# A change to a kernel

A Trainium2 kernel in raw Bass. Each change is traced through the code before it is run; then its result is given, and at the end why.

## The inputs

The reference program's inputs, by name, type and shape:

~~~text
x: float32 [2500, 256]
src: int32 [40000]
dst: int32 [40000]
edge_type_8: int32 [40000]
L0_gnn_W1: float32 [8, 256, 256]
L0_gnn_self_w1: float32 [256, 256]
L0_gnn_b1: float32 [256]
L0_gnn_W2: float32 [8, 256, 256]
L0_gnn_self_w2: float32 [256, 256]
L0_gnn_b2: float32 [256]
L0_ffn_gate_w: float32 [256, 8]
L0_ffn_gate_b: float32 [8]
L0_ffn_w1: float32 [8, 256, 1024]
L0_ffn_b1: float32 [8, 1024]
L0_ffn_w2: float32 [8, 1024, 256]
L0_ffn_b2: float32 [8, 256]
~~~

## The kernel

This version passes the check below. Parts that the changes do not touch are left out, as marked.

~~~python
from contextlib import ExitStack
import numpy as np
import concourse.bass as bass
from concourse import mybir
F32 = mybir.dt.float32
I32 = mybir.dt.int32
U32 = mybir.dt.uint32
ALU = mybir.AluOpType
ACT = mybir.ActivationFunctionType
AX = mybir.AxisListType
N, D, R, E = 2500, 256, 8, 40000
P = 125
NK = N // P
H = D // 128
TERMS = R + 1
CHUNKS = E // P
GROUP_CHUNKS = 16
GROUPS = CHUNKS // GROUP_CHUNKS
WIN = 16
KEYS = R * WIN
GROUP_WIN = 152
WINDOW_PASSES = -(-N // WIN)
NPAD = ((WINDOW_PASSES - 1) * WIN + GROUP_WIN + 127) // 128 * 128
EDGE_TILE, EDGE_TILES = 80, 4
RING = 16
HOTS = 8
OFFSETS = 8
SUMS = 4
STAGE = 8
STAGES = GROUP_CHUNKS // STAGE
SPAN = GROUP_WIN * R * H
SUMMED_CREDIT = RING + 1
ADDED_CREDIT = SUMMED_CREDIT + 1
W_STEPS = R * H * H
SELF_BLOCKS = 5
SELF_COLS = N // SELF_BLOCKS
EPS = 1e-5
EXPERTS, FF = 8, 1024
FT = FF // 128
CAP = -(-5 * N // (4 * EXPERTS))
SLOT_TILE, SLOT_TILES = 98, 4
SLOTS = SLOT_TILE * SLOT_TILES
assert RING == GROUP_CHUNKS and CAP <= SLOTS and GROUPS % 2 == 0 and RING % STAGE == 0 and GROUP_CHUNKS % RING == 0
B2_AT = EXPERTS * FT
GNN_AT = B2_AT + EXPERTS * H
BIASES = GNN_AT + 2 * H
NO_ROW = 8192
FLT_MAX = 3.4028234663852886e38
NAN_INF_TO = 10000.0
def w_steps_after(u):
    first, slots = 1, GROUP_CHUNKS - 3
    done = lambda v: min(W_STEPS, max(0, (v - first) * W_STEPS // slots))
    return range(done(u), done(u + 1))
def build(nc, io, out):
    with ExitStack() as ctx:
        def sb(name, shape, dt=F32):
            return ctx.enter_context(nc.sbuf_tensor(name, shape, dt))
        def sem(name):
            return ctx.enter_context(nc.semaphore(name))
        table = [nc.dram_tensor(f"table{l}", (N, D), F32, kind="Internal").ap() for l in range(2)]
        disp = nc.dram_tensor("dispatched", (EXPERTS * SLOTS, 2 * D), F32, kind="Internal").ap()
        slot_map = nc.dram_tensor("slot_map", (EXPERTS * SLOTS, 2), U32, kind="Internal").ap()
        rows = sb("rows", [P, NK, 2, D])
        f_rows, x_rows = rows[:, :, 0, :], rows[:, :, 1, :]
        cols = [sb(f"cols{i}", [128, H, NPAD]) for i in range(2)]
        accum = sb("accum", [128, 2 * SPAN])
        weights = [sb(f"weights{l}", [128, H, TERMS, D]) for l in range(2)]
        ring = sb("ring", [P, RING, D])
        hot = sb("hot", [P, HOTS, KEYS])
        ring_flat = ring[:, :, :].rearrange("p q d -> p (q d)")
        edges_i = ring_flat[:EDGE_TILE, 0:1500].bitcast(I32).rearrange("q (j t e) -> q j t e", j=3, t=EDGE_TILES)
        edges_f = ring_flat[:EDGE_TILE, 1500:3000].rearrange("q (j t e) -> q j t e", j=3, t=EDGE_TILES)
        edges_t = sb("edges_t", [P, 3, CHUNKS + GROUP_CHUNKS])
        spans = sb("spans", [EDGE_TILE, 2, EDGE_TILES])
        low, spread, place_in_group = (ring_flat[0:1, 3000 + i * CHUNKS:3000 + (i + 1) * CHUNKS] for i in range(3))
        first_start = sb("first_start", [1, CHUNKS])[:, :]
        flag = sb("flag", [1, 16])
        start_row = sb("start_row", [1, CHUNKS])
        off_f = sb("off_f", [1, CHUNKS])
        off_i = sb("off_i", [1, CHUNKS], I32)
        base_i = sb("base_i", [1, GROUPS], I32)
        passes_i = sb("passes_i", [1, 1], I32)
        key = sb("key", [P, CHUNKS + HOTS])
# ... lines 84 to 118 left out
        def slot_tiles(flat, at):
            return flat[:SLOT_TILE, at:at + SLOT_TILES * D].rearrange("p (j d) -> p j d", j=SLOT_TILES)
# ... lines 121 to 127 left out
        bank = [ctx.enter_context(nc.psum_tensor(f"bank{i}", [128, 512], F32)) for i in range(8)]
        chunk_sum = [bank[4 + i][:, 0:H * KEYS].rearrange("p (h k) -> p h k", h=H) for i in range(SUMS)]
        edges_in, gate_in, bias_in = sem("edges_in"), sem("gate_in"), sem("bias_in")
        x_in = [sem(f"x_in{i}") for i in range(4)]
        weights_in = [sem("weights_in0"), sem("weights_in1")]
        consts = sem("consts")
        dve_consts = sem("dve_consts")
# ... lines 135 to 146 left out
        L = []
        for l in range(2):
            s = lambda name: sem(f"{name}_{l}")
            L.append(dict(
                table_in=s("table_in"), rows_out=s("rows_out"), starts=s("starts"), starts_wide=s("starts_wide"),
                keyed=s("keyed"), staged=s("staged"), slot=[s(f"slot{q}") for q in range(RING)],
                hot=s("hot"), summed=s("summed"), added=s("added"), zeroed=s("zeroed"), w_done=s("w_done"),
                w_added=s("w_added"), self_done=s("self_done"), self_out=s("self_out"), cols_in=s("cols_in"),
                complete=s("complete"), relu=s("relu"), back=s("back"), back_a=s("back_a"), back_v=s("back_v"),
                claimed=s("claimed")))
        logits_done, scores_ready, exps_ready = sem("logits_done"), sem("scores_ready"), sem("exps_ready")
        totals_ready, before_ready = sem("totals_ready"), sem("before_ready")
        slots_ready, info_ready = sem("slots_ready"), sem("info_ready")
        pair = lambda name: [sem(f"{name}0"), sem(f"{name}1")]
        ew1_in, ew2_in, slot_rows_in, slot_res_in, info_in = map(
            pair, ("ew1_in", "ew2_in", "slot_rows_in", "slot_res_in", "info_in"))
        slots_turned, slot_cols_v, slot_cols_a = sem("slots_turned"), sem("slot_cols_v"), sem("slot_cols_a")
        mid_done, mid_a, mid_v = sem("mid_done"), sem("mid_a"), sem("mid_v")
        y_done, y_cols_in = sem("y_done"), sem("y_cols_in")
        y_turned, y_scaled, y_range, y_result, y_sent = (
            sem("y_turned"), sem("y_scaled"), sem("y_range"), sem("y_result"), pair("y_sent"))
        def passes_of(eng):
            eng.wait_ge(passes_ready, 1)
            return eng.value_load(passes_i[0:1, 0:1], min_val=1, max_val=WINDOW_PASSES)
        def strided_cols(buf, h, k0, nk):
            return buf[:, h, 0:N].rearrange("c (p k) -> c k p", k=NK)[:, k0:k0 + nk, :]
        block = ctx.enter_context(nc.Block())
        @block.sync
        def _(sp):
            x_v = io["x"].rearrange("(p k) d -> p k d", k=NK)
            for i in range(4):
                sp.dma_start(x_rows[:, 5 * i:5 * i + 5, :], x_v[:, 5 * i:5 * i + 5, :]).then_inc(x_in[i], 16)
            sp.dma_start(bias_rows[0:B2_AT, :], io["L0_ffn_b1"].rearrange("e (t c) -> (e t) c", c=128))\
              .then_inc(bias_in, 16)
            sp.dma_start(bias_rows[B2_AT:GNN_AT, :], io["L0_ffn_b2"].rearrange("e (h c) -> (e h) c", c=128))\
              .then_inc(bias_in, 16)
            for l in range(2):
                at = GNN_AT + H * l
                sp.dma_start(bias_rows[at:at + H, :], io[f"L0_gnn_b{l + 1}"].rearrange("(h c) -> h c", c=128))\
                  .then_inc(bias_in, 16)
            def load_weights(l):
                for h in range(H):
                    sp.dma_start(weights[l][:, h, 0:R, :],
                                 io[f"L0_gnn_W{l + 1}"][:, h * 128:h * 128 + 128, :].rearrange("r c o -> c r o"))\
                      .then_inc(weights_in[l], 16)
                    sp.dma_start(weights[l][:, h, R, :], io[f"L0_gnn_self_w{l + 1}"][h * 128:h * 128 + 128, :])\
                      .then_inc(weights_in[l], 16)
            t_v = table[0].rearrange("(p k) d -> p k d", k=NK)
            for i in range(5):
# ... lines 196 to 216 left out
            def load_w1(e, v):
                sp.dma_start(ew1[v], io["L0_ffn_w1"][bass.ds(e, 1), :, :].rearrange("a (h c) f -> c (a h) f", c=128))\
                  .then_inc(ew1_in[v], 16)
            def load_w2(e, v):
                sp.dma_start(ew2[v], io["L0_ffn_w2"][bass.ds(e, 1), :, :].rearrange("a (t c) d -> c (a t) d", c=128))\
                  .then_inc(ew2_in[v], 16)
            def slot_part(e, part):
                return disp[bass.ds(e * SLOTS, SLOTS), part * D:(part + 1) * D].rearrange(
                    "(p j) d -> p j d", j=SLOT_TILES)
            def load_info(e, v):
                sp.dma_start(slot_info[v][:, :, :], slot_map[bass.ds(e * SLOTS, SLOTS), :].rearrange(
                    "(p j) w -> p j w", j=SLOT_TILES)).then_inc(info_in[v], 16)
# ... lines 229 to 256 left out
        def _(pool):
# ... lines 258 to 275 left out
            def normalise(nth):
                pool.wait_ge(norm_ready, nth)
                for k in range(3, NK, 4):
                    pool.tensor_scalar(f_rows[:, k, :], x_rows[:, k, :], ln[:, 0, k:k + 1], ln[:, 4, k:k + 1],
                                       ALU.subtract, ALU.mult).then_inc(rows_ready_p, 1)
            normalise(1)
            for l in range(2):
                S = L[l]
                passes = passes_of(pool)
                with pool.Fori(0, passes) as k:
                    with pool.Fori(0, GROUPS) as g:
                        for u in range(GROUP_CHUNKS):
                            q = u % RING
                            if u % STAGE == 0:
                                pool.wait_ge(S["staged"], k * (GROUPS * STAGES) + g * STAGES + (u // STAGE + 1))
                                pool.wait_ge(S["summed"],
                                             k * CHUNKS + g * GROUP_CHUNKS + (u + STAGE + SUMMED_CREDIT - RING))
                                pool.sem_inc(S["claimed"], 1)
                                pool.wait_ge(S["table_in"], 5 * 16)
                            pool.indirect_dma_start(
                                ring[:, q, :], None, table[l],
                                bass.IndirectOffsetOnAxis(ap=stage[:, u // STAGE, u % STAGE:u % STAGE + 1], axis=0),
                            ).then_inc(S["slot"][q], 16)
            normalise(2)
            def to_slots(dest, source, done):
                for k in range(NK):
                    pool.indirect_dma_start(
                        dest, bass.IndirectOffsetOnAxis(ap=slot_to[:, k:k + 1], axis=0), source(k), None,
                        bounds_check=EXPERTS * SLOTS - 1, oob_is_err=False).then_inc(done, 16)
            pool.wait_ge(disp_zero, (2 * EXPERTS + 1) * 16)
            pool.wait_ge(slots_ready, 1)
# ... lines 307 to 309 left out
            for k in range(NK):
                pool.indirect_dma_start(
                    out, bass.IndirectOffsetOnAxis(ap=token_over[:, k:k + 1], axis=0), x_rows[:, k, :], None,
                    bounds_check=N - 1, oob_is_err=False).then_inc(over_out, 16)
            def send(half, v):
                e = half * 2 + v
# ... lines 316 to 323 left out
                for j in range(SLOT_TILES):
                    pool.indirect_dma_start(
                        out, bass.IndirectOffsetOnAxis(ap=slot_info[v][:, j, 0:1], axis=0), y_out[v][:, j, :], None,
                        bounds_check=N - 1, oob_is_err=False).then_inc(y_sent[v], 16)
            with pool.Fori(0, EXPERTS // 2) as half:
                for v in range(2):
# ... lines 330 to 334 left out
        def _(act):
            for j, name in enumerate(("dst", "edge_type_8", "src")):
                act.dma_start(edges_i[:, j, :, :],
                              io[name].rearrange("(t q e) -> q t e", q=EDGE_TILE, e=P)).then_inc(edges_in, 16)
            act.wait_ge(edges_in, 3 * 16)
            for j in range(3):
                nc.scalar.activation(edges_f[:, j], edges_i[:, j], ACT.Copy).then_inc(edges_as_f, 1)
            act.wait_ge(edges_turned, 3)
            nc.scalar.activation(edges_t[:, 0, 0:CHUNKS], bank[4][:P, 0:CHUNKS], ACT.Copy).then_inc(edges_copied, 1)
            nc.scalar.activation(edges_t[:, 1, 0:CHUNKS], bank[5][:P, 0:CHUNKS], ACT.Copy, scale=float(WIN), bias=1.0)\
                .then_inc(edges_copied, 1)
            nc.scalar.activation(edges_t[:, 2, CHUNKS:], bank[6][:P, 0:GROUP_CHUNKS], ACT.Copy)
            nc.scalar.activation(edges_t[:, 2, 0:CHUNKS], bank[6][:P, 0:CHUNKS], ACT.Copy).then_inc(edges_copied, 1)
            act.drain()
            def stage_indices(l, c, s):
                nc.scalar.activation(stage[:, s, :], edges_t[:, 2, bass.ds(c, STAGE)], ACT.Copy)\
                    .then_inc(L[l]["staged"], 1)
            def clear_accum(l, odd):
                nc.scalar.activation(
                    accum[:, bass.ds(odd * SPAN, SPAN)].rearrange("c (a b) -> c a b", b=GROUP_WIN),
                    zeros[:, None, 0:GROUP_WIN].to_broadcast([128, R * H, GROUP_WIN]), ACT.Copy)\
                    .then_inc(L[l]["zeroed"], 1)
            for s in range(STAGES):
                stage_indices(0, s * STAGE, s)
            act.wait_ge(consts, 1)
            clear_accum(0, 0)
            act.wait_ge(bias_turned, 1)
            nc.scalar.activation(bias_cols[:, :], bank[3][:, 0:BIASES], ACT.Copy)\
                .then_inc(bias_copied, 1)
            act.wait_ge(var_ready, 1)
            nc.scalar.activation(ln[:, 3, :], ln[:, 2, :], ACT.Sqrt).then_inc(std_ready, 1)
            def turned_out(first, count, per, dest):
                for i in range(count):
                    act.wait_ge(turned, first + i + 1)
                    nc.scalar.activation(dest(i), bank[4 + (first + i) % 4][:, 0:4 * per]
                                         .rearrange("c (k p) -> c k p", k=4), ACT.Copy).then_inc(turned_used, 1)
            def dest_cols(buf):
                return lambda i: strided_cols(buf, i % H, 4 * (i // H), 4)
            turned_out(0, 5 * H, P, dest_cols(cols[0]))
            for l in range(2):
                S = L[l]
                act.wait_ge(bias_copied, 1)
                at = GNN_AT + H * l
                for i in range(SELF_BLOCKS * H):
                    b, h = i // H, i % H
                    act.wait_ge(S["self_done"], i + 1)
                    nc.scalar.activation(cols[1 - l][:, h, b * SELF_COLS:(b + 1) * SELF_COLS],
                                         bank[4 + i % 4][:, 0:SELF_COLS], ACT.Identity,
                                         bias=bias_cols[:, at + h:at + h + 1]).then_inc(S["self_out"], 1)
                passes = passes_of(act)
                with act.Fori(0, passes) as k:
                    with act.Fori(0, GROUPS) as g:
                        for s in range(STAGES):
                            act.wait_ge(S["slot"][(s + 1) * STAGE - 1], k * (GROUPS * 16) + g * 16 + 16)
                            stage_indices(l, g * GROUP_CHUNKS + (GROUP_CHUNKS + s * STAGE), s)
                        act.wait_ge(S["w_done"], k * (GROUPS * H) + g * H + 2 * H)
                        clear_accum(l, (g + 1) % 2)
                if l == 0:
                    for i in range(0, NK // 2, 2):
                        act.wait_ge(S["back"], i + 1)
                        nc.scalar.activation(f_rows[:, 2 * i:2 * i + 2, :],
                                             bank[4 + i % 4][:P, :].rearrange("p (k d) -> p k d", k=2), ACT.Relu)\
                            .then_inc(S["back_a"], 1)
                    for s in range(STAGES):
                        stage_indices(1, s * STAGE, s)
                    clear_accum(1, 0)
                    act.wait_ge(S["back"], NK // 2)
                    nc.scalar.activation(cols[1][:, 1, 0:N], cols[1][:, 1, 0:N], ACT.Relu).then_inc(S["relu"], 1)
            act.drain().then_inc(clears_done, 1)
            act.wait_ge(var_ready, 2)
            nc.scalar.activation(ln[:, 3, :], ln[:, 2, :], ACT.Sqrt).then_inc(std_ready, 1)
            turned_out(5 * H, 5 * H, P, dest_cols(cols[1]))
            act.wait_ge(scores_ready, 1)
            nc.scalar.activation(lg[:, 1], lg[:, 0], ACT.Exp).then_inc(exps_ready, 1)
            def expert(half, v, first):
                e = half * 2 + v
                act.wait_ge(slots_turned, e * H + 2)
                nc.scalar.activation(slot_cols[v][:, 1, :], bank[5][:, 0:SLOTS], ACT.Copy).then_inc(slot_cols_a, 1)
                for t in range(0, FT, 2):
                    act.wait_ge(mid_done, e * FT + (t + 1))
                    nc.scalar.activation(hmid[v][:, t, :], bank[0][:, 0:SLOTS], ACT.Relu,
                                         bias=bias_cols[:, bass.ds(e * FT + t, 1)]).then_inc(mid_a, 1)
                if not first:
                    scale(half - (1 - v), 1 - v)
                for h in range(H):
                    act.wait_ge(y_done, e * H + (h + 1))
                    nc.scalar.activation(y_cols[v][:, h, :], bank[6 + h][:, 0:SLOTS], ACT.Identity,
                                         bias=bias_cols[:, bass.ds(B2_AT + e * H + h, 1)]).then_inc(y_cols_in, 1)
            def scale(half, v):
                e = half * 2 + v
                act.wait_ge(info_in[v], half * 16 + 16)
                for j in range(SLOT_TILES):
                    act.wait_ge(y_turned, e * 2 + (j // 2 + 1))
                    nc.scalar.activation(y_raw[v][:, j, :], bank[2 + j // 2][:SLOT_TILE, j % 2 * D:(j % 2 + 1) * D],
                                         ACT.Copy, scale=slot_info[v][:, j, 1:2].bitcast(F32)).then_inc(y_scaled, 1)
            expert(0, 0, True)
            expert(0, 1, False)
            with act.Fori(1, EXPERTS // 2) as half:
# ... lines 433 to 436 left out
        def _(pe):
            pe.wait_ge(consts, 1)
            for j in range(3):
                pe.wait_ge(edges_as_f, j + 1)
                for t in range(EDGE_TILES):
                    last = nc.tensor.transpose(bank[4 + j][:P, t * EDGE_TILE:(t + 1) * EDGE_TILE], edges_f[:, j, t, :],
                                               ident[0:EDGE_TILE, 0:EDGE_TILE])
                last.then_inc(edges_turned, 1)
            pe.wait_ge(spans_done, 1)
            for m in range(2):
                for t in range(EDGE_TILES):
                    last = nc.tensor.matmul(bank[m][0:1, t * EDGE_TILE:(t + 1) * EDGE_TILE], spans[:, m, t:t + 1],
                                            ident[0:EDGE_TILE, 0:EDGE_TILE], start=True, stop=True)
            last.then_inc(spans_turned, 1)
            pe.wait_ge(bias_in, 4 * 16)
            nc.tensor.transpose(bank[3][:, 0:BIASES], bias_rows[:, :], ident[0:BIASES, 0:BIASES])\
                .then_inc(bias_turned, 1)
            def turn_rows(first, rows, ready):
                for i in range(5 * H):
                    k0, h, n = 4 * (i // H), i % H, first + i
                    pe.wait_ge(rows_ready, ready * (NK // 4 * 3) + k0 // 4 * 3 + 3)
                    pe.wait_ge(rows_ready_p, ready * (NK // 4) + k0 // 4 + 1)
                    if i >= 4:
                        pe.wait_ge(turned_used, n - 3)
                    for j in range(4):
                        last = nc.tensor.transpose(bank[4 + n % 4][:, j * P:(j + 1) * P],
                                                   rows[:, k0 + j, h * 128:(h + 1) * 128], ident[0:P, 0:P])
                    last.then_inc(turned, 1)
            pe.wait_ge(edges_copied, 3)
            turn_rows(0, f_rows, 0)
            for l in range(2):
                S = L[l]
                pe.sem_inc(S["summed"], SUMMED_CREDIT)
                pe.sem_inc(S["w_done"], 2 * H)
                feats = cols[l]
                if l == 0:
                    pe.wait_ge(turned_used, 5 * H)
                else:
                    pe.wait_ge(L[0]["relu"], 2)
                    pe.wait_ge(L[0]["back_a"], 5)
                    pe.wait_ge(L[0]["back_v"], 5)
                pe.wait_ge(weights_in[l], 2 * H * 16)
                for i in range(SELF_BLOCKS * H):
                    b, ho = i // H, i % H
                    if i >= 4:
                        pe.wait_ge(S["self_out"], i - 3)
                    for h in range(H):
                        last = nc.tensor.matmul(bank[4 + i % 4][:, 0:SELF_COLS],
                                                weights[l][:, h, R, ho * 128:(ho + 1) * 128],
                                                feats[:, h, b * SELF_COLS:(b + 1) * SELF_COLS],
                                                start=(h == 0), stop=(h == H - 1))
                    last.then_inc(S["self_done"], 1)
                pe.wait_ge(S["self_out"], SELF_BLOCKS * H)
                def weight_step(k, g, w):
                    ho, r, h = w // (R * H), w % (R * H) // H, w % H
                    if w == 0:
                        pe.wait_ge(S["added"], k * CHUNKS + g * GROUP_CHUNKS + ADDED_CREDIT)
                    if r == h == 0:
                        pe.wait_ge(S["w_added"], k * (GROUPS * H) + (g - 1) * H + (ho + 1))
                    at = ((g - 1) % 2) * SPAN + (h * R + r) * GROUP_WIN
                    ins = nc.tensor.matmul(bank[2 + ho][:, 0:GROUP_WIN], weights[l][:, h, r, ho * 128:(ho + 1) * 128],
                                           accum[:, bass.ds(at, GROUP_WIN)],
                                           start=(r == h == 0), stop=(w % (R * H) == R * H - 1))
                    if w % (R * H) == R * H - 1:
                        ins.then_inc(S["w_done"], 1)
                def group(k, g, first=False):
                    chunks = pe.snap(k * CHUNKS + g * GROUP_CHUNKS)
                    hots = pe.snap(k * (CHUNKS + HOTS) + g * GROUP_CHUNKS)
                    gathers = pe.snap(k * (GROUPS * 16) + g * 16)
                    for u in range(GROUP_CHUNKS):
                        q = u % RING
                        pe.wait_ge(S["slot"][q], gathers + 16)
                        pe.wait_ge(S["hot"], hots + (u + 1))
                        pe.wait_ge(S["added"], chunks + (u + ADDED_CREDIT - SUMS + 1))
                        for h in range(H):
                            last = nc.tensor.matmul(chunk_sum[u % SUMS][:, h, :], ring[:, q, h * 128:(h + 1) * 128],
                                                    hot[:, u % HOTS, :], start=True, stop=True)
                        last.then_inc(S["summed"], 1)
                        if not first:
                            for w in w_steps_after(u):
                                weight_step(k, g, w)
                passes = passes_of(pe)
                with pe.Fori(0, passes) as k:
                    pe.wait_ge(S["starts"], k + 1)
                    nc.tensor.matmul(bank[0][:P, 0:CHUNKS], ones[0:1, 0:P], start_row[0:1, :], start=True, stop=True)\
                        .then_inc(S["starts_wide"], 1)
                    group(k, 0, first=True)
                    with pe.Fori(1, GROUPS) as g:
                        group(k, g)
                    for w in range(W_STEPS):
                        weight_step(k, GROUPS, w)
                res = cols[1 - l]
                pe.wait_ge(S["complete"], 1)
                for i in range(NK // 2):
                    if i >= 4:
                        if l == 0 and i % 2 == 0:
                            pe.wait_ge(S["back_a"], (i - 4) // 2 + 1)
                        elif l == 0:
                            pe.wait_ge(S["back_v"], (i - 4) // 2 + 1)
                        else:
                            pe.wait_ge(S["back_v"], i - 3)
                    for j in range(4):
                        k0, h = 2 * i + j // H, j % H
                        last = nc.tensor.transpose(bank[4 + i % 4][:P, j * 128:(j + 1) * 128],
                                                   strided_cols(res, h, k0, 1)[:, 0, :], ident[:, :])
                    last.then_inc(S["back"], 1)
            pe.wait_ge(L[1]["back_v"], NK // 2)
            turn_rows(5 * H, f_rows, 1)
            pe.wait_ge(turned_used, 2 * 5 * H)
            pe.wait_ge(gate_in, 2 * 16)
            for k in range(NK):
                for h in range(H):
                    last = nc.tensor.matmul(bank[2][:P, k * EXPERTS:(k + 1) * EXPERTS],
                                            strided_cols(cols[1], h, k, 1)[:, 0, :], gate_w[:, h, :],
                                            start=(h == 0), stop=(h == H - 1))
            last.then_inc(logits_done, 1)
            pe.wait_ge(totals_ready, 1)
            nc.tensor.matmul(bank[3][:P, 0:EXPERTS], tri[:, :], counts[:, :, NK - 1], start=True, stop=True)\
                .then_inc(before_ready, 1)
            def turn_slots(half, v):
                e = half * 2 + v
                pe.wait_ge(slot_rows_in[v], half * 16 + 16)
                for h in range(H):
                    pe.wait_ge(slot_cols_a if h else slot_cols_v, e + 1)
                    for j in range(SLOT_TILES):
                        last = nc.tensor.transpose(bank[4 + h][:, j * SLOT_TILE:(j + 1) * SLOT_TILE],
                                                   slot_rows[v][:, j, h * 128:(h + 1) * 128],
                                                   ident[0:SLOT_TILE, 0:SLOT_TILE])
                    last.then_inc(slots_turned, 1)
            def turn_back(half, v):
                e = half * 2 + v
                pe.wait_ge(y_cols_in, e * H + H)
                if not (isinstance(e, int) and e == 0):
                    pe.wait_ge(y_scaled, e * SLOT_TILES)
                for j in range(SLOT_TILES):
                    for h in range(H):
                        at = j % 2 * D + h * 128
                        last = nc.tensor.transpose(bank[2 + j // 2][:SLOT_TILE, at:at + 128],
                                                   y_cols[v][:, h, j * SLOT_TILE:(j + 1) * SLOT_TILE], ident[:, :])
                    if j % 2:
                        last.then_inc(y_turned, 1)
            def expert(half, v, first=False, last_one=False):
                e = half * 2 + v
                pe.wait_ge(slot_cols_v, e + 2)
                pe.wait_ge(slot_cols_a, e + 2)
                pe.wait_ge(ew1_in[v], half * 16 + 16)
                for t in range(FT):
                    pe.wait_ge(mid_v if t % 2 else mid_a, e * (FT // 2) + (t // 2 + 1))
                    for h in range(H):
                        last = nc.tensor.matmul(bank[t % 2][:, 0:SLOTS], ew1[v][:, h, t * 128:(t + 1) * 128],
                                                slot_cols[v][:, h, :], start=(h == 0), stop=(h == H - 1))
                    last.then_inc(mid_done, 1)
                if not first:
                    turn_back(half - (1 - v), 1 - v)
# ... lines 591 to 595 left out
                for ho in range(H):
                    if not first:
                        pe.wait_ge(y_cols_in, e * H)
                    for t in range(FT):
                        last = nc.tensor.matmul(bank[6 + ho][:, 0:SLOTS], ew2[v][:, t, ho * 128:(ho + 1) * 128],
                                                hmid[v][:, t, :], start=(t == 0), stop=(t == FT - 1))
                    last.then_inc(y_done, 1)
            turn_slots(0, 0)
            expert(0, 0, first=True)
# ... lines 605 to 612 left out
        def _(dve):
            V = nc.vector
# ... lines 615 to 621 left out
            def layer_norm(nth, arrived):
# ... lines 623 to 646 left out
                for k in range(NK):
                    if k % 4 != 3:
                        V.tensor_scalar(f_rows[:, k, :], x_rows[:, k, :], ln[:, 0, k:k + 1], ln[:, 4, k:k + 1],
                                        ALU.subtract, ALU.mult).then_inc(rows_ready, 1)
            layer_norm(1, lambda k: dve.wait_ge(x_in[k // 5], 16))
            dve.wait_ge(spans_turned, 1)
            V.tensor_copy(low, bank[0][0:1, 0:CHUNKS])
            def by_group(v):
                return v.rearrange("a (g c) -> a g c", c=GROUP_CHUNKS)
            def of_first(v):
                return by_group(v)[:, :, 0:1].to_broadcast([1, GROUPS, GROUP_CHUNKS])
# ... lines 658 to 679 left out
            for l in range(2):
                S = L[l]
# ... lines 682 to 685 left out
                def windows(k):
                    dve.drain()
                    V.tensor_scalar(start_row[:, :], first_start, moved, None, ALU.add).then_inc(S["starts"], 1)
                    dve.drain()
                    V.tensor_tensor(moved, moved, step, ALU.add)
                    V.tensor_tensor(by_group(off_f[:, :]), by_group(start_row[:, :]), of_first(start_row[:, :]),
                                    ALU.subtract)
                    V.tensor_copy(base_i[:, :], by_group(start_row[:, :])[:, :, 0])
                    dve.drain()
                    V.tensor_copy(off_i[:, :], off_f[:, :])
                    dve.wait_ge(edges_copied, 3)
                    dve.wait_ge(S["starts_wide"], k + 1)
                    V.tensor_tensor(key_t[:, 0, :], edges_t[:, 0, 0:CHUNKS], bank[0][:P, 0:CHUNKS], ALU.subtract)
                    dve.drain()
                    V.tensor_tensor(key_t[:, 1, :], key_t[:, 0, :], edges_t[:, 1, 0:CHUNKS], ALU.add)
                    V.tensor_scalar(key_t[:, 2, :], key_t[:, 0, :], 0.0, None, ALU.is_ge)
                    dve.drain()
                    V.scalar_tensor_tensor(key_t[:, 2, :], key_t[:, 0, :], float(WIN), key_t[:, 2, :],
                                           ALU.is_lt, ALU.mult)
                    dve.drain()
                    V.tensor_tensor(key_t[:, 1, :], key_t[:, 1, :], key_t[:, 2, :], ALU.mult)
                    dve.drain()
                    V.tensor_scalar(key[:, 0:CHUNKS], key_t[:, 1, :], -1.0, None, ALU.add)
                    dve.drain()
                def one_hot(c, u):
                    V.tensor_scalar(hot[:, u % HOTS, :], key_iota[:, :], key[:, bass.ds(c, 1)],
                                    None, ALU.is_equal).then_inc(S["hot"], 1)
                def add_chunk(chunks, buf, off, u):
                    at = accum[:, bass.ds(buf, SPAN)].rearrange("c (h r n) -> c h r n", h=H, r=R)\
                        [:, :, :, bass.ds(off, WIN)]
                    dve.wait_ge(S["summed"], chunks + (u + SUMMED_CREDIT + 1))
                    dve.wait_ge(S["added"], chunks + (u + ADDED_CREDIT))
                    V.tensor_tensor(at, chunk_sum[u % SUMS].rearrange("c h (r n) -> c h r n", r=R), at, ALU.add)\
                        .then_inc(S["added"], 1)
                def add_weighted(k, g, ho):
                    base = dve.value_load(base_i[0:1, bass.ds(g - 1, 1)], min_val=0, max_val=NPAD - GROUP_WIN)
                    at = res[:, ho, bass.ds(base, GROUP_WIN)]
                    dve.wait_ge(S["w_done"], k * (GROUPS * H) + g * H + (ho + 3))
                    dve.wait_ge(S["w_added"], k * (GROUPS * H) + g * H + ho)
                    V.tensor_tensor(at, bank[2 + ho][:, 0:GROUP_WIN], at, ALU.add).then_inc(S["w_added"], 1)
                def group(k, g, first=False):
                    chunks = dve.snap(k * CHUNKS + g * GROUP_CHUNKS)
                    column = dve.snap(g * GROUP_CHUNKS)
                    buf = dve.snap((g % 2) * SPAN)
                    for u in range(GROUP_CHUNKS):
                        if u % OFFSETS == 0:
                            dve.load(off_regs, off_i[0:1, bass.ds(column + u, OFFSETS)])
                            offs = [dve.snap(r, min_val=0, max_val=GROUP_WIN - WIN) for r in off_regs]
                        if u == 0:
                            dve.wait_ge(S["zeroed"], k * GROUPS + g + 1)
                        add_chunk(chunks, buf, offs[u % OFFSETS], u)
                        one_hot(column + (u + HOTS), u)
                        if not first and u in (GROUP_CHUNKS // 2 + 1, GROUP_CHUNKS - 1):
                            add_weighted(k, g, int(u == GROUP_CHUNKS - 1))
                passes = passes_of(dve)
                dve.wait_ge(S["self_out"], SELF_BLOCKS * H)
                with dve.Fori(0, passes) as k:
                    windows(k)
                    for u in range(HOTS):
                        one_hot(u, u)
                    group(k, 0, first=True)
                    with dve.Fori(1, GROUPS) as g:
                        group(k, g)
                    for ho in range(H):
                        add_weighted(k, GROUPS, ho)
                dve.drain().then_inc(S["complete"], 1)
                if l == 0:
                    for i in range(1, NK // 2, 2):
                        dve.wait_ge(S["back"], i + 1)
                        V.tensor_scalar(f_rows[:, 2 * i:2 * i + 2, :],
                                        bank[4 + i % 4][:P, :].rearrange("p (k d) -> p k d", k=2), 0.0, None, ALU.max)\
                            .then_inc(S["back_v"], 1)
                    dve.wait_ge(S["back"], NK // 2)
                    V.tensor_scalar(res[:, 0, 0:N], res[:, 0, 0:N], 0.0, None, ALU.max).then_inc(S["relu"], 1)
                else:
                    for i in range(NK // 2):
                        dve.wait_ge(S["back"], i + 1)
                        V.tensor_tensor(x_rows[:, 2 * i:2 * i + 2, :], x_rows[:, 2 * i:2 * i + 2, :],
                                        bank[4 + i % 4][:P, :].rearrange("p (k d) -> p k d", k=2), ALU.add)\
                            .then_inc(S["back_v"], 1)
            layer_norm(2, lambda k: dve.wait_ge(L[1]["back_v"], k // 2 + 1))
            wide = [P, NK, EXPERTS]
            dve.wait_ge(logits_done, 1)
            dve.wait_ge(gate_in, 2 * 16)
            V.tensor_tensor(lg[:, 0], bank[2][:P, 0:NK * EXPERTS].rearrange("p (k e) -> p k e", k=NK),
                            gate_b[:, None, :].to_broadcast(wide), ALU.add)
            dve.drain()
            V.tensor_reduce(tok[:, 0, :], lg[:, 0], AX.X, ALU.max)
            dve.drain()
            V.tensor_tensor(lg[:, 0], lg[:, 0], tok[:, 0, :, None].to_broadcast(wide), ALU.subtract)\
                .then_inc(scores_ready, 1)
            dve.wait_ge(exps_ready, 1)
# ... lines 778 to 780 left out
            dve.drain()
            V.tensor_tensor(lg[:, 2], lg[:, 1], tok[:, 2, :, None].to_broadcast(wide), ALU.mult)
            dve.drain()
            best = tok[:, 3, :]
            V.tensor_reduce(best, lg[:, 2], AX.X, ALU.max)
            dve.drain()
            V.tensor_tensor(lg[:, 3], lg[:, 2], tok[:, 3, :, None].to_broadcast(wide), ALU.is_equal)
            dve.drain()
            V.scalar_tensor_tensor(lg[:, 0], e_iota[:, None, :].to_broadcast(wide), float(-EXPERTS), lg[:, 3],
                                   ALU.add, ALU.mult)
            dve.drain()
# ... lines 792 to 800 left out
            for e in range(EXPERTS):
                last = V.tensor_tensor_scan(counts[:, e, :], picked[:, e, :], zeros[:P, 0:NK], 0.0, ALU.add, ALU.add)
            last.then_inc(totals_ready, 1)
            dve.wait_ge(before_ready, 1)
            place = lg[:, 1].rearrange("p k e -> p (k e)").rearrange("p (e k) -> p e k", e=EXPERTS)
# ... lines 806 to 832 left out
            def result(half, v):
# ... lines 834 to 844 left out
                V.tensor_tensor(y_out[v], y_out[v], slot_res[v], ALU.add).then_inc(y_result, 1)
            def expert(half, v, first):
                e = half * 2 + v
                dve.wait_ge(slots_turned, e * H + 1)
                V.tensor_copy(slot_cols[v][:, 0, :], bank[4][:, 0:SLOTS]).then_inc(slot_cols_v, 1)
                for t in range(1, FT, 2):
                    dve.wait_ge(mid_done, e * FT + (t + 1))
                    V.tensor_scalar(hmid[v][:, t, :], bank[1][:, 0:SLOTS],
                                    bias_cols[:, bass.ds(e * FT + t, 1)], 0.0, ALU.add, ALU.max).then_inc(mid_v, 1)
                if not first:
                    result(half - (1 - v), 1 - v)
# ... lines 856 to 863 left out
INPUTS = ["x", "src", "dst", "edge_type_8", "L0_gnn_W1", "L0_gnn_self_w1", "L0_gnn_b1", "L0_gnn_W2",
          "L0_gnn_self_w2", "L0_gnn_b2", "L0_ffn_gate_w", "L0_ffn_gate_b", "L0_ffn_w1", "L0_ffn_b1",
          "L0_ffn_w2", "L0_ffn_b2"]
SHAPES = {"x": (N, D), "src": (E,), "dst": (E,), "edge_type_8": (E,),
# ... lines 868 to 871 left out
def declare(nc):
    io = {n: nc.dram_tensor(f"in_{n}", SHAPES[n], I32 if n in ("src", "dst", "edge_type_8") else F32,
                            kind="ExternalInput").ap() for n in INPUTS}
    build(nc, io, nc.dram_tensor("out", (N, D), F32, kind="ExternalOutput").ap())
def kernel(**inputs):
    import concourse.bacc as bacc
    from concourse.bass_utils import run_bass_kernel_spmd
    nc = bacc.Bacc("TRN2", target_bir_lowering=False, num_devices=1)
    declare(nc)
    arrays = {f"in_{n}": np.ascontiguousarray(inputs[n]) for n in INPUTS}
    return run_bass_kernel_spmd(nc, [arrays], core_ids=[0]).results[0]["out"]
~~~

## The check

Each version is built for the chip and then run in the instruction-level simulator with its race detector on. The run must end, and the outputs must be finite and agree with the reference within bounds. A version can fail by a data race, a semaphore race, a deadlock, NaN or inf, wrong values, a read of memory that it has not written, or a refusal by the build. The simulator fills memory that was never written with NaN and refuses most reads of bytes that still belong to an earlier tile. The race detector takes semaphore waits and drains, with what follows from them, as order. Queue order serves between TensorE's matmuls and transposes, except in the row-tile case below; on another engine it does not order a compute instruction's write after an earlier compute instruction's read, whatever the distance. It also counts as data races, when nothing orders them, two engines on one PSUM bank and 32-partition quadrant, reads included; two matmuls from different row tiles of one tiling mode into one bank and quadrant; and two Pool instructions in which different Q7 cores both read or both write the same 16 partitions, the cores being counted from each operand's start partition. A wait on an engine's compute instruction covers its earlier compute instructions. Most reads of SBUF or PSUM bytes last written under another tensor's name are refused, padding included.

## Change 1, to the kernel above

~~~diff
--- before.py
+++ after.py
@@ -34,12 +34,14 @@
 W_STEPS = R * H * H
 SELF_BLOCKS = 5
 SELF_COLS = N // SELF_BLOCKS
+SELF_AT = 4
 EPS = 1e-5
 EXPERTS, FF = 8, 1024
 FT = FF // 128
 CAP = -(-5 * N // (4 * EXPERTS))
 SLOT_TILE, SLOT_TILES = 98, 4
 SLOTS = SLOT_TILE * SLOT_TILES
+assert SELF_AT + SELF_BLOCKS * H <= GROUP_CHUNKS
 assert RING == GROUP_CHUNKS and CAP <= SLOTS and GROUPS % 2 == 0 and RING % STAGE == 0 and GROUP_CHUNKS % RING == 0
 B2_AT = EXPERTS * FT
 GNN_AT = B2_AT + EXPERTS * H
@@ -165,6 +167,8 @@
         y_done, y_cols_in = sem("y_done"), sem("y_cols_in")
         y_turned, y_scaled, y_range, y_result, y_sent = (
             sem("y_turned"), sem("y_scaled"), sem("y_range"), sem("y_result"), pair("y_sent"))
+        def in_register(eng, value):
+            return value if isinstance(value, int) else eng.snap(value)
         def passes_of(eng):
             eng.wait_ge(passes_ready, 1)
             return eng.value_load(passes_i[0:1, 0:1], min_val=1, max_val=WINDOW_PASSES)
@@ -373,22 +377,28 @@
             turned_out(0, 5 * H, P, dest_cols(cols[0]))
             for l in range(2):
                 S = L[l]
+                def ahead(k, g):
+                    for s in range(STAGES):
+                        act.wait_ge(S["slot"][(s + 1) * STAGE - 1], k * (GROUPS * 16) + g * 16 + 16)
+                        stage_indices(l, g * GROUP_CHUNKS + (GROUP_CHUNKS + s * STAGE), s)
+                    act.wait_ge(S["w_done"], k * (GROUPS * H) + g * H + 2 * H)
+                    clear_accum(l, (g + 1) % 2)
+                passes = passes_of(act)
+                ahead(0, 0)
                 act.wait_ge(bias_copied, 1)
                 at = GNN_AT + H * l
                 for i in range(SELF_BLOCKS * H):
                     b, h = i // H, i % H
                     act.wait_ge(S["self_done"], i + 1)
                     nc.scalar.activation(cols[1 - l][:, h, b * SELF_COLS:(b + 1) * SELF_COLS],
-                                         bank[4 + i % 4][:, 0:SELF_COLS], ACT.Identity,
+                                         bank[2 + i % 2][:, 0:SELF_COLS], ACT.Identity,
                                          bias=bias_cols[:, at + h:at + h + 1]).then_inc(S["self_out"], 1)
-                passes = passes_of(act)
-                with act.Fori(0, passes) as k:
-                    with act.Fori(0, GROUPS) as g:
-                        for s in range(STAGES):
-                            act.wait_ge(S["slot"][(s + 1) * STAGE - 1], k * (GROUPS * 16) + g * 16 + 16)
-                            stage_indices(l, g * GROUP_CHUNKS + (GROUP_CHUNKS + s * STAGE), s)
-                        act.wait_ge(S["w_done"], k * (GROUPS * H) + g * H + 2 * H)
-                        clear_accum(l, (g + 1) % 2)
+                with act.Fori(1, GROUPS) as g:
+                    ahead(0, g)
+                with act.If(passes > 1):
+                    with act.Fori(1, passes) as k:
+                        with act.Fori(0, GROUPS) as g:
+                            ahead(k, g)
                 if l == 0:
                     for i in range(0, NK // 2, 2):
                         act.wait_ge(S["back"], i + 1)
@@ -475,18 +485,16 @@
                     pe.wait_ge(L[0]["relu"], 2)
                     pe.wait_ge(L[0]["back_a"], 5)
                     pe.wait_ge(L[0]["back_v"], 5)
-                pe.wait_ge(weights_in[l], 2 * H * 16)
-                for i in range(SELF_BLOCKS * H):
+                def self_step(i):
                     b, ho = i // H, i % H
-                    if i >= 4:
-                        pe.wait_ge(S["self_out"], i - 3)
+                    if i >= 2:
+                        pe.wait_ge(S["self_out"], i - 1)
                     for h in range(H):
-                        last = nc.tensor.matmul(bank[4 + i % 4][:, 0:SELF_COLS],
+                        last = nc.tensor.matmul(bank[2 + i % 2][:, 0:SELF_COLS],
                                                 weights[l][:, h, R, ho * 128:(ho + 1) * 128],
                                                 feats[:, h, b * SELF_COLS:(b + 1) * SELF_COLS],
                                                 start=(h == 0), stop=(h == H - 1))
                     last.then_inc(S["self_done"], 1)
-                pe.wait_ge(S["self_out"], SELF_BLOCKS * H)
                 def weight_step(k, g, w):
                     ho, r, h = w // (R * H), w % (R * H) // H, w % H
                     if w == 0:
@@ -499,10 +507,10 @@
                                            start=(r == h == 0), stop=(w % (R * H) == R * H - 1))
                     if w % (R * H) == R * H - 1:
                         ins.then_inc(S["w_done"], 1)
-                def group(k, g, first=False):
-                    chunks = pe.snap(k * CHUNKS + g * GROUP_CHUNKS)
-                    hots = pe.snap(k * (CHUNKS + HOTS) + g * GROUP_CHUNKS)
-                    gathers = pe.snap(k * (GROUPS * 16) + g * 16)
+                def group(k, g, between=lambda u: None):
+                    chunks = in_register(pe, k * CHUNKS + g * GROUP_CHUNKS)
+                    hots = in_register(pe, k * (CHUNKS + HOTS) + g * GROUP_CHUNKS)
+                    gathers = in_register(pe, k * (GROUPS * 16) + g * 16)
                     for u in range(GROUP_CHUNKS):
                         q = u % RING
                         pe.wait_ge(S["slot"][q], gathers + 16)
@@ -512,19 +520,31 @@
                             last = nc.tensor.matmul(chunk_sum[u % SUMS][:, h, :], ring[:, q, h * 128:(h + 1) * 128],
                                                     hot[:, u % HOTS, :], start=True, stop=True)
                         last.then_inc(S["summed"], 1)
-                        if not first:
-                            for w in w_steps_after(u):
-                                weight_step(k, g, w)
-                passes = passes_of(pe)
-                with pe.Fori(0, passes) as k:
+                        between(u)
+                def self_steps(u):
+                    if u == SELF_AT:
+                        pe.wait_ge(weights_in[l], 2 * H * 16)
+                    if SELF_AT <= u < SELF_AT + SELF_BLOCKS * H:
+                        self_step(u - SELF_AT)
+                def one_pass(k, between=lambda u: None):
                     pe.wait_ge(S["starts"], k + 1)
                     nc.tensor.matmul(bank[0][:P, 0:CHUNKS], ones[0:1, 0:P], start_row[0:1, :], start=True, stop=True)\
                         .then_inc(S["starts_wide"], 1)
-                    group(k, 0, first=True)
+                    group(k, 0, between)
+                    if isinstance(k, int):
+                        pe.wait_ge(S["self_out"], SELF_BLOCKS * H)
                     with pe.Fori(1, GROUPS) as g:
-                        group(k, g)
+                        def weight_steps(u):
+                            for w in w_steps_after(u):
+                                weight_step(k, g, w)
+                        group(k, g, weight_steps)
                     for w in range(W_STEPS):
                         weight_step(k, GROUPS, w)
+                passes = passes_of(pe)
+                one_pass(0, self_steps)
+                with pe.If(passes > 1):
+                    with pe.Fori(1, passes) as k:
+                        one_pass(k)
                 res = cols[1 - l]
                 pe.wait_ge(S["complete"], 1)
                 for i in range(NK // 2):
@@ -724,9 +744,9 @@
                     dve.wait_ge(S["w_added"], k * (GROUPS * H) + g * H + ho)
                     V.tensor_tensor(at, bank[2 + ho][:, 0:GROUP_WIN], at, ALU.add).then_inc(S["w_added"], 1)
                 def group(k, g, first=False):
-                    chunks = dve.snap(k * CHUNKS + g * GROUP_CHUNKS)
-                    column = dve.snap(g * GROUP_CHUNKS)
-                    buf = dve.snap((g % 2) * SPAN)
+                    chunks = in_register(dve, k * CHUNKS + g * GROUP_CHUNKS)
+                    column = in_register(dve, g * GROUP_CHUNKS)
+                    buf = in_register(dve, (g % 2) * SPAN)
                     for u in range(GROUP_CHUNKS):
                         if u % OFFSETS == 0:
                             dve.load(off_regs, off_i[0:1, bass.ds(column + u, OFFSETS)])
@@ -738,16 +758,21 @@
                         if not first and u in (GROUP_CHUNKS // 2 + 1, GROUP_CHUNKS - 1):
                             add_weighted(k, g, int(u == GROUP_CHUNKS - 1))
                 passes = passes_of(dve)
-                dve.wait_ge(S["self_out"], SELF_BLOCKS * H)
-                with dve.Fori(0, passes) as k:
+                def one_pass(k):
                     windows(k)
                     for u in range(HOTS):
                         one_hot(u, u)
                     group(k, 0, first=True)
+                    if isinstance(k, int):
+                        dve.wait_ge(S["self_out"], SELF_BLOCKS * H)
                     with dve.Fori(1, GROUPS) as g:
                         group(k, g)
                     for ho in range(H):
                         add_weighted(k, GROUPS, ho)
+                one_pass(0)
+                with dve.If(passes > 1):
+                    with dve.Fori(1, passes) as k:
+                        one_pass(k)
                 dve.drain().then_inc(S["complete"], 1)
                 if l == 0:
                     for i in range(1, NK // 2, 2):
~~~

### Trace

1. Hunks in order.
- Constants: `SELF_AT = 4` and an assert, 4 + 10 <= 16.
- `in_register`: an int stays an int, anything else is snapped.
- ACT: `passes_of` and `ahead(0, 0)` (stage, accum half 1, `staged`, `zeroed`) move before the self outputs. These now read `bank[2 + i % 2]`. The loop splits into pass 0 and `act.If(passes > 1)`.
- PE: the self loop becomes `self_step`, on banks 2 and 3, waiting `self_out` i-1.
- PE `group` takes `between`. `self_steps` holds the `weights_in` wait, and `one_pass` holds the `self_out` wait after group 0.
- DVE: snaps become `in_register`. The `self_out` wait moves after group 0, and the pass loop splits.

2. Constants: CHUNKS = 320, GROUPS = 20, H = 2, W_STEPS = 32, RING = 16, SUMMED_CREDIT = 17, ADDED_CREDIT = 18. Self steps i = 0..9 fall at u = 4..13. A self output is 500 fp32 = 2000 bytes, inside one 2 KiB bank. The assert holds.

3. Can ACT's `ahead(0, 0)` wait on something that needs the self outputs? It waits `slot[7]` >= 16, `slot[15]` >= 16 and `w_done` >= 4. Pool's gathers of group 0 wait `staged` 1 and 2 (given earlier by ACT), `summed` >= 9 at u = 0 and >= 17 at u = 8 (the credit alone is 17), and `table_in`. `w_done` >= 4 is the credit `pe.sem_inc(S["w_done"], 2 * H)`. No PE chunk is needed. In layer 1 `table_in` comes from SP lines left out. The printed producers of the new rows are `back_a` and `back_v`, both before this point on ACT and DVE.

4. Does the PE loop close? At u = 4 PE needs `slot[4]` >= 16, `hot` >= 5 and `added` >= 19. DVE issues 8 one-hots before its group and adds chunk 0 once `summed` >= 18 and `zeroed` >= 1. Self step 0 runs at u = 4 and step 1 at u = 5. Step 2 at u = 6 waits `self_out` >= 1, which ACT gives after `self_done` >= 1, and by step 3 ACT gets there. Step 9 at u = 13 waits 8. Then `self_out` >= 10 is met by ACT alone, and DVE's same wait after group 0 likewise. ACT's `ahead(0, 1)` needs `slot[7]` >= 32. Pool gets there with `staged` >= 3 (from `ahead(0, 0)`) and `summed` >= 16 + 9 = 25, eight PE chunks. No cycle.

5. Banks 2 and 3 during self. Step i writes bank 2 + i % 2, and the wait i-1 covers ACT's reads 0..i-2, so the previous reader of that bank has finished. After group 0, `pe.wait_ge(S["self_out"], SELF_BLOCKS * H)` precedes every `weight_step` write to the same banks. DVE reads these banks first in group 1, u = 9, after its own `self_out` wait and `w_done` >= 0 + 2 + 3 = 5.

6. Does step 1 collide in layer 0 with ACT's read of `bank[3]` for `bias_cols`? PE never waits `bias_copied`. It does wait `turned_used` >= 10 before the group, and those increments sit on ACT instructions after the bias copy. A wait on an engine's compute instruction covers its earlier compute instructions. For layer 1 the last readers of banks 2 and 3 are DVE's `add_weighted`, ahead of `dve.drain().then_inc(S["complete"], 1)`, which PE waited for.

7. Banks 4 to 7 now take chunk sums immediately, without self work and its final wait between. Layer 0: the last readers are `turned_out`, all ten covered by `turned_used` >= 10. Edge copies from these banks are covered by `edges_copied` >= 3. Layer 1: the readers of the turned-back rows are five on ACT and five on DVE, covered by `back_a` >= 5 and `back_v` >= 5. The Trainium skill asks for guarding by bank and quadrant; ACT is on 2 and 3 and DVE on 4 to 7 in group 0, so they never share one.

8. Accum half 1 is cleared earlier. In layer 0 nobody has used it. In layer 1 the last PE reads are `weight_step(k, 20, w)`, with (20-1) % 2 = 1, exactly this half. The `w_done` credit of layer 1 is a bare `sem_inc`, and the Trainium skill warns that a sequencer increment by itself, with no wait before it, is no completion signal. A closing order is found without it: ACT waited `L[0]["back"]` >= 10 before the layer-1 stage writes, PE made those increments after `complete`, and DVE reached `complete` after `w_done` for the last reads. DVE's own accum writes precede `complete` too.

9. Accum counts: clear(l, 0) gives `zeroed` 1 and `ahead(0, 0)` gives 2. DVE group 1 waits 2. `ahead(0, 1)` waits `w_done` >= 2 + 4 = 6, both halves of group 1's products, which read half 0, then clears half 0. Last trip g = 19 waits 42, clears half 0 and gives `zeroed` 21. Pass 1 group 0 waits 20 + 0 + 1 = 21. The totals are those of the old single loop.

10. Removed DVE wait before `windows(0)`: what did it order? DVE now writes `start_row`, `off_f`, `base_i` and `off_i` while PE may still be turning rows. In layer 1 the old reader of `start_row` was the starts matmul, already waited for by `starts_wide`. `key_t`, `key` and `hot` are written after `starts_wide` k+1, whose PE matmul follows the `turned_used` or `relu`/`back` waits. The old `hot` readers of layer 0 are covered by `summed` in `add_chunk`. The placing of `key_t` is left out, and nothing printed makes it overlap the self operands.

11. `res` contents: ACT writes `cols[1 - l]` during group 0, while DVE touches only accum and hot. The first read and write of `res` by DVE is after `self_out` >= 10. Self reads `feats`, and no one writes it then. `weights[l]` is first read at u = 4 after `weights_in` >= 64, and the weight steps come later on PE.

12. Stage and ring: ACT overwrites `stage[:, s, :]` only after `slot` 7 or 15 reaches 16, as many trips as before. Pool cannot refill slot 7 before `staged` 3 and `summed` 25, so each slot wait sees one set of increments. Ring slots 11 to 15 still overlie DVE's row-0 scratch, but Pool's waits did not change and it starts after `passes_ready`.

13. Ints and registers: `group(0, 0)` gives ints 0, and `bass.ds(0 + u, OFFSETS)`, `bass.ds(0, SPAN)` and `key[:, bass.ds(8, 1)]` are static slices. `one_hot(u, u)` and `clear_accum(0, 0)` already took ints. `weight_step(0, 20, w)` uses `at` = SPAN + (h * 8 + r) * 152, at most 2432 + 15 * 152 = 4712, and 4712 + 152 = 4864 = 2 * SPAN, in bounds. For k a register, `isinstance(k, int)` is false and no second `self_out` wait is emitted. `weight_steps` closes over the current `g`.

14. One pass only: the `If` is skipped on ACT, PE and DVE, while Pool runs `Fori(0, 1)`, so all four agree. With several passes, k = 1.. follows with the same formulas; `starts` k+1 = 2 matches the second `windows`. `passes` on ACT is read earlier, after `passes_ready`; Pool and DVE already needed that without any self output. An engine-level `If` on a loaded value is the only new builder form, and nothing printed speaks against it.

15. Weighing: no fault was found. The riskiest new access is PE's write of `bank[3]` in self step 1, against ACT's bias read in layer 0 and DVE's product reads before layer 1. `pe.wait_ge(turned_used, 5 * H)` closes the first and `pe.wait_ge(S["complete"], 1)` the second. What remains open is the left-out SP waits and buffer placement. The forecast is that the version should pass.

Verdict before the run: it passes the check (chance of passing: 86 in 100).

### Result

The version passed the check.

## Why change 1 passed

A near version failed with a data race:

~~~text
PsumBankConflict: PSUM bank conflict (core 0): PE WRITE(bank2) and the earlier Activation READ(bank2) both use PSUM bank 2, partitions 0-31, and nothing orders them: the earlier instruction is Activation instruction #37 and engine PE is only synchronized with Activation instructions through #36.
Prior Instruction I-765 : ACT Activation wait:S[self_done_0]>=9 out=[dt.float32@cols1_set+2000:[[5376, 128], [1, 500]]] in=[dt.float32@bank2_set:[[512, 128], [1, 500]], dt.float32@bias_cols_set+80:[[84, 128], [1, 1]], 1, 0] func=ActivationFunctionType.Identity  update:S[self_out_0]++1
[cut]
~~~

From that version to this one:

~~~diff
--- before.py
+++ after.py
@@ -396,7 +396,8 @@
                 with act.Fori(1, GROUPS) as g:
                     ahead(0, g)
-                with act.Fori(1, passes) as k:
-                    with act.Fori(0, GROUPS) as g:
-                        ahead(k, g)
+                with act.If(passes > 1):
+                    with act.Fori(1, passes) as k:
+                        with act.Fori(0, GROUPS) as g:
+                            ahead(k, g)
                 if l == 0:
                     for i in range(0, NK // 2, 2):
@@ -531,4 +532,6 @@
                         .then_inc(S["starts_wide"], 1)
                     group(k, 0, between)
+                    if isinstance(k, int):
+                        pe.wait_ge(S["self_out"], SELF_BLOCKS * H)
                     with pe.Fori(1, GROUPS) as g:
                         def weight_steps(u):
@@ -540,6 +543,7 @@
                 passes = passes_of(pe)
                 one_pass(0, self_steps)
-                with pe.Fori(1, passes) as k:
-                    one_pass(k)
+                with pe.If(passes > 1):
+                    with pe.Fori(1, passes) as k:
+                        one_pass(k)
                 res = cols[1 - l]
                 pe.wait_ge(S["complete"], 1)
@@ -767,6 +771,7 @@
                         add_weighted(k, GROUPS, ho)
                 one_pass(0)
-                with dve.Fori(1, passes) as k:
-                    one_pass(k)
+                with dve.If(passes > 1):
+                    with dve.Fori(1, passes) as k:
+                        one_pass(k)
                 dve.drain().then_inc(S["complete"], 1)
                 if l == 0:
~~~

The tight place is the handover of banks 2 and 3 from the self products to the weight products. ACT reads `bank[2 + i % 2]` for i = 0..9. Inside the self steps PE waits `self_out` >= i - 1, so step 9 waits only for 8, which covers reads 0..7. Read 8 (bank 2) and read 9 (bank 3) remain open. The first weight product comes in group 1 after u = 1, since `w_steps_after(1)` gives w = 0 and 1, and it writes bank 2. Its wait `added` >= 16 + 18 = 34 covers DVE's sixteen adds of group 0, all before DVE's own `self_out` wait. `slot[0]` >= 32 needs `staged` 3, which ACT gives in `ahead(0, 0)`, before the self outputs. Neither implies read 8.

PE's `pe.wait_ge(S["self_out"], SELF_BLOCKS * H)` after group 0 closes both reads. The near version lacks it. Its message names the ACT read of bank 2 with wait `self_done_0` >= 9, so i = 8, instruction #37, with PE synchronized only through #36, which is i = 7. The PE instruction is not named; it is likely weight step 0 of group 1.

The deciding rule is the Trainium skill's PSUM page: a TensorE write and a ScalarE read in one bank and quadrant must be ordered. The message applies it. The `If` guards do not bear on this.

On a chip. No chip run of this version is shown, and a pass in the simulator leaves that open.

The trace in hindsight. The forecast was right. One detail of step 8 is false: ACT waits `L[0]["back"]` >= 10 only after the first layer-1 stage writes and `clear_accum(1, 0)`, which follow the wait for 9. The order it argues for still holds, since the wait for 10 precedes `ahead(0, 0)` of layer 1 and every `back` increment comes after `complete`. Step 5 decided it: it counted that the wait "i-1 covers ACT's reads 0..i-2" and quoted the full `self_out` wait before "every `weight_step` write to the same banks". Step 15 named another access as riskiest, the write of `bank[3]` after the bias read, while the near run broke at step 5's handover. The result settles for the simulator the doubt of step 14 about an engine-level `If` on a loaded value. Steps 3 and 10 leaned in part on left-out lines (`table_in` of layer 1, the placing of `key_t`); the pass reports no fault there.

To carry over. When a prologue phase is folded into a software-pipelined loop and its PSUM banks are shared with the next phase, count which reads the rolling wait leaves uncovered at the end (here the last two) and find the wait on the writing engine itself that covers them before its first write of the next phase.
